# First full raw-Bass kernel: grouped-query causal attention with RoPE and three-way bf16 operand splits, a pipelined row-max bank plan, post-layernorm, and a top-2-of-8 expert layer

A Trainium2 kernel in raw Bass, reviewed for correctness before it was run.

## The reference

~~~python
import numpy as np
import jax
import jax.numpy as jnp
def _softmax(x, axis=-1):
    return jax.nn.softmax(x, axis=axis)
def _gelu(x):
    return jax.nn.gelu(x, approximate=True)
def _silu(x):
    return jax.nn.silu(x)
def _sigmoid(x):
    return jax.nn.sigmoid(x)
def _layernorm(x, axis=-1, eps=1e-05):
    m = jnp.mean(x, axis=axis, keepdims=True)
    v = jnp.var(x, axis=axis, keepdims=True)
    return (x - m) / jnp.sqrt(v + eps)
def _scatter_add(tgt, idx, src, axis=0):
    return tgt.at[idx].add(src)
def _segment_sum(src, seg, n):
    return jax.ops.segment_sum(src, seg, n)
kernel_name = 'mk_seq_postln_d1_jaxref_r8_ef3ef9'
def setup_inputs(seed: int=0):
    np.random.seed(seed)
    _w = jnp.asarray
    def _L0_attn_setup():
        import jax, jax.numpy as jnp
        import numpy as np
        HIDDEN = 512
        NHQ = 32
        NHKV = 8
        HEAD_DIM = HIDDEN // NHQ
        THETA = 10000.0
        def _rope(x, theta_base):
            b, h, s, d = x.shape
            inv_freq = 1.0 / theta_base ** (jnp.arange(0, d, 2, dtype=jnp.float32)[:d // 2] / d)
            freqs = jnp.arange(s, dtype=jnp.float32)[:, None] * inv_freq[None, :]
            cos = jnp.cos(freqs).astype(x.dtype)
            sin = jnp.sin(freqs).astype(x.dtype)
            x1, x2 = (x[..., :d // 2], x[..., d // 2:])
            return jnp.concatenate([x1 * cos - x2 * sin, x2 * cos + x1 * sin], axis=-1)
        key = jax.random.key(seed)
        ks = jax.random.split(key, 5)
        std = 1.0 / np.sqrt(HIDDEN)
        x = jax.random.normal(ks[0], (2, 256, HIDDEN), dtype=jnp.float32)
        Wq = jax.random.normal(ks[1], (HIDDEN, HIDDEN), dtype=jnp.float32) * std
        Wk = jax.random.normal(ks[2], (HIDDEN, NHKV * HEAD_DIM), dtype=jnp.float32) * std
        Wv = jax.random.normal(ks[3], (HIDDEN, NHKV * HEAD_DIM), dtype=jnp.float32) * std
        Wo = jax.random.normal(ks[4], (HIDDEN, HIDDEN), dtype=jnp.float32) * std
        return {'x': x, 'Wq': Wq, 'Wk': Wk, 'Wv': Wv, 'Wo': Wo}
    _L0_attn_in = _L0_attn_setup()
    def _L0_ffn_setup():
        import jax, jax.numpy as jnp
        import numpy as np
        TOP_K = 2
        key = jax.random.key(seed)
        k0, k1, k2 = jax.random.split(key, 3)
        B, S, D, H, E = (4, 256, 512, 512, 8)
        sc = 1.0 / np.sqrt(D).astype(np.float32)
        x = jax.random.normal(k0, (B, S, D), dtype=jnp.float32)
        W_gate = jax.random.normal(k1, (D, E), dtype=jnp.float32) * sc
        b_gate = jnp.zeros((E,), dtype=jnp.float32)
        W_e = jax.random.normal(k2, (E, D, H), dtype=jnp.float32) * sc
        b_e = jnp.zeros((E, H), dtype=jnp.float32)
        return {'x': x, 'W_gate': W_gate, 'b_gate': b_gate, 'W_e': W_e, 'b_e': b_e}
    _L0_ffn_in = _L0_ffn_setup()
    _d = {'L0_attn_x': _L0_attn_in['x'], 'L0_attn_Wq': _L0_attn_in['Wq'], 'L0_attn_Wk': _L0_attn_in['Wk'], 'L0_attn_Wv': _L0_attn_in['Wv'], 'L0_attn_Wo': _L0_attn_in['Wo'], 'L0_ffn_W_gate': _L0_ffn_in['W_gate'], 'L0_ffn_b_gate': _L0_ffn_in['b_gate'], 'L0_ffn_W_e': _L0_ffn_in['W_e'], 'L0_ffn_b_e': _L0_ffn_in['b_e']}
    _x0 = _d['L0_attn_x']
    _d['L0_attn_x'] = jax.random.normal(jax.random.fold_in(jax.random.key(seed), 1), (2, 1024, 512), dtype=_x0.dtype)
    del _x0
    return _d
def reference(L0_attn_x, L0_attn_Wq, L0_attn_Wk, L0_attn_Wv, L0_attn_Wo, L0_ffn_W_gate, L0_ffn_b_gate, L0_ffn_W_e, L0_ffn_b_e):
    def _L0_attn_ref(x, Wq, Wk, Wv, Wo):
        import jax, jax.numpy as jnp
        import numpy as np
        HIDDEN = 512
        NHQ = 32
        NHKV = 8
        HEAD_DIM = HIDDEN // NHQ
        THETA = 10000.0
        def _rope(x, theta_base):
            b, h, s, d = x.shape
            inv_freq = 1.0 / theta_base ** (jnp.arange(0, d, 2, dtype=jnp.float32)[:d // 2] / d)
            freqs = jnp.arange(s, dtype=jnp.float32)[:, None] * inv_freq[None, :]
            cos = jnp.cos(freqs).astype(x.dtype)
            sin = jnp.sin(freqs).astype(x.dtype)
            x1, x2 = (x[..., :d // 2], x[..., d // 2:])
            return jnp.concatenate([x1 * cos - x2 * sin, x2 * cos + x1 * sin], axis=-1)
        b, s, _ = x.shape
        q_per_kv = NHQ // NHKV
        q = (x @ Wq).reshape(b, s, NHQ, HEAD_DIM).transpose(0, 2, 1, 3)
        k = (x @ Wk).reshape(b, s, NHKV, HEAD_DIM).transpose(0, 2, 1, 3)
        v = (x @ Wv).reshape(b, s, NHKV, HEAD_DIM).transpose(0, 2, 1, 3)
        q = _rope(q, THETA)
        k = _rope(k, THETA)
        qg = q.reshape(b, NHKV, q_per_kv, s, HEAD_DIM)
        scores = jnp.einsum('bkgqd,bkmd->bkgqm', qg, k) / np.sqrt(HEAD_DIM)
        causal = jnp.tril(jnp.ones((s, s), dtype=bool))
        scores = jnp.where(causal, scores, -jnp.inf)
        attn = jax.nn.softmax(scores, axis=-1)
        out = jnp.einsum('bkgqm,bkmd->bkgqd', attn, v)
        out = out.reshape(b, NHQ, s, HEAD_DIM).transpose(0, 2, 1, 3).reshape(b, s, HIDDEN)
        return out @ Wo
    def _L0_ffn_ref(x, W_gate, b_gate, W_e, b_e):
        import jax, jax.numpy as jnp
        import numpy as np
        TOP_K = 2
        logits = x @ W_gate + b_gate
        _, top_idx = jax.lax.top_k(logits, TOP_K)
        y_all = jax.nn.relu(jnp.einsum('bsd,edh->bseh', x, W_e) + b_e)
        y = jnp.take_along_axis(y_all, top_idx[..., None], axis=2)
        return y.mean(axis=2)
    x = L0_attn_x
    x = _layernorm(x + _L0_attn_ref(x, L0_attn_Wq, L0_attn_Wk, L0_attn_Wv, L0_attn_Wo), axis=-1)
    x = _layernorm(x + _L0_ffn_ref(x, L0_ffn_W_gate, L0_ffn_b_gate, L0_ffn_W_e, L0_ffn_b_e), axis=-1)
    return x
_drawn_inputs = setup_inputs
def setup_inputs(seed=0):
    import zlib
    import numpy as np
    out = dict(_drawn_inputs(seed))
    spreads = {'L0_ffn_b_gate': (0.0, 0.1), 'L0_ffn_b_e': (0.0, 0.1)}
    factors = {}
    for name, (base, spread) in spreads.items():
        noise = np.random.default_rng([zlib.crc32(name.encode()), seed]).standard_normal(out[name].shape)
        drawn = base * np.exp(spread * noise) if base else spread * noise
        out[name] = jnp.asarray(drawn.astype(out[name].dtype))
    for name, factor in factors.items():
        out[name] = (out[name] * factor).astype(out[name].dtype)
    return out
~~~

## The kernel

A first version; none has passed the check yet.

The kernel computes the whole block in three phases with hand-placed semaphores. It projects and rotates q and k and splits each into three bf16 parts in DRAM. It then runs 16 (batch, kv-head) units whose scores come from 96 part rows plus three rows carrying the negated row maximum. While one unit's scores, exponentials and weighted sums run, the next unit's row maxima and the output transposes share two PSUM banks under a static plan. A last loop over 16 token tiles does the output projection, both layernorms, the routing and the eight experts.

~~~python
from contextlib import ExitStack
import concourse.bass as bass
from concourse import mybir
F32 = mybir.dt.float32
BF16 = mybir.dt.bfloat16
U32 = mybir.dt.uint32
ALU = mybir.AluOpType
ACT = mybir.ActivationFunctionType
AX = mybir.AxisListType
P = 128
B, S, D = 2, 1024, 512
T = B * S
HQ, HKV, DH = 32, 8, 16
G = HQ // HKV
HALF = DH // 2
E = 8
KC = D // P
QT = S // P
CH = 512
NCHUNK = T // CH
UNITS = B * HKV
SCALE = DH ** -0.5
EPS = 1e-5
MASKED = -3.0e38
QPART = [0, 0, 1, 0, 1, 2]
KPART = [0, 1, 0, 2, 1, 0]
ROWS = len(QPART) * DH
MROW = ROWS
RING = 3
LOADS = 13
STEPS = [(0, kb) for kb in range(4)] + [(1, kb) for kb in range(8)]
NSTEP = len(STEPS)
DIAG = [s for s, (half, kb) in enumerate(STEPS) if kb * P >= half * CH]
VW = 32
def step_cols(s):
    half, kb = STEPS[s]
    return max(kb * P - half * CH, 0)
def q_col(h, q):
    return (q // CH * G + h) * CH + q % CH
def max_uses():
    uses = [[], []]
    for qt in range(QT):
        half, rem = qt // 4, qt % 4
        if half:
            for h in range(G):
                uses[1].append(([(h, qt, 0, CH, 0)], 0))
        n = (rem + 1) * P
        per = {1: 4, 2: 2, 3: 1, 4: 1}[rem + 1]
        for h0 in range(0, G, per):
            uses[half].append(([(h0 + a, qt, half * CH, n, a * n) for a in range(per)], half))
    return uses
MAXUSES = max_uses()
def bank_plan(with_out, with_max):
    seq = []
    if with_max:
        seq = [("mx", 0, u) for u in range(len(MAXUSES[0]))]
        b = [("mx", 1, u) for u in range(len(MAXUSES[1]))]
        seq += b[:3] + [("mt", 0)] + b[3:] + [("mt", 1)]
    if with_out:
        seq.insert(min(2, len(seq)), ("ot", 1, 1))
        seq.insert(min(28, len(seq)), ("ot", 0, 0))
    per = -(-len(seq) * 10 // NSTEP) / 10
    steps = [[] for _ in range(NSTEP)]
    for k, use in enumerate(seq):
        s = min(int(k / per), NSTEP - 1)
        if use == ("ot", 0, 0):
            s = max(s, 8)
        steps[s].append((k, use))
    return seq, steps
SEQ, SEQ_STEPS = bank_plan(True, True)
SEQ_LAST, LAST_STEPS = bank_plan(True, False)
PRO = [u for u in SEQ if u[0] != "ot"]
NUSE, NPRO = len(SEQ), len(PRO)
assert NUSE % 2 == 0 and NPRO % 2 == 0
OT_A = SEQ.index(("ot", 0, 0))
OT_B = SEQ.index(("ot", 1, 1))
MT_AT = [SEQ.index(("mt", 0)), SEQ.index(("mt", 1))]
MT_PRO = [PRO.index(("mt", 0)), PRO.index(("mt", 1))]
LAST_B = SEQ_LAST.index(("ot", 1, 1))
MX_END = [[k for k, u in enumerate(seq) if u[:2] == ("mx", 0)][-1] for seq in (PRO, SEQ)]
def layer(nc, xT, x, wq, wk, wv, wo, wg, bg, we, be, cos, sin, ksin, out):
    ctx = ExitStack()
    with ctx:
        def sb(name, shape, dt):
            return ctx.enter_context(nc.sbuf_tensor(name, shape, dt))
        def sem(name):
            return ctx.enter_context(nc.semaphore(name))
        q_parts = nc.dram_tensor("q_parts", [3, 2, UNITS * HALF, 2, G, CH], BF16, kind="Internal").ap()
        k_parts = nc.dram_tensor("k_parts", [3, 2, UNITS * HALF, S], BF16, kind="Internal").ap()
        attn = sb("attn", [P, (UNITS + 1) * CH + P * 4], F32)
        x_ch = attn[:, 0:2 * KC * CH].rearrange("p (b k t) -> p b k t", b=2, k=KC)
        arena = sb("arena", [P, E * KC * D], F32)
        q_ring = arena[:, 0:6144].bitcast(BF16).rearrange("p (r n) -> p r n", r=RING)
        v_all = arena[:, 6144:10240]
        probs = arena[:, 10240:16384].rearrange("p (b h t) -> p b h t", b=3, h=G)
        we_sb = arena[:, :].rearrange("p (e k n) -> p e k n", e=E, k=KC)
        k_ring = sb("k_ring", [P, RING, S], BF16)
        v_ring = sb("v_ring", [P, RING, QT * VW], F32)
        rope_t = probs[:, 0:2]
        roped = probs[:, 2].rearrange("p (b a) t -> p b a t", b=2)
        resid = sb("resid", [P, 2, 2, CH], F32)
        parts = sb("parts", [P, 2, 3, 2, CH], BF16)
        wq_sb = sb("wq_sb", [P, KC, D], F32)
        wk_sb = sb("wk_sb", [P, KC, P], F32)
        wv_sb = sb("wv_sb", [P, KC, P], F32)
        cos_sb = sb("cos_sb", [P, S], F32)
        sin_sb = sb("sin_sb", [P, S], F32)
        ksin_sb = sb("ksin_sb", [P, S], F32)
        ident = sb("ident", [P, P], F32)
        identb = sb("identb", [P, P], BF16)
        mask = sb("mask", [P, G, P], BF16)
        o_sb = sb("o_sb", [P, 2, CH], F32)
        rden = sb("rden", [P, 2, 16], F32)
        pmax = sb("pmax", [P, 16, 2], F32)
        nmax = sb("nmax", [P, 2, 16], F32)
        nres = sb("nres", [P, 2, 2, 16], F32)
        nparts = sb("nparts", [P, 2, 48], BF16)
        mt_sb = sb("mt_sb", [48, 2, P], BF16)
        wo_sb = sb("wo_sb", [P, KC, D], F32)
        wg_sb = sb("wg_sb", [P, KC, E], F32)
        be_sb = sb("be_sb", [1, E, D], F32)
        bg_sb = sb("bg_sb", [P, E], F32)
        eidx = sb("eidx", [P, E], F32)
        ones = sb("ones", [1, P], F32)
        eps_sb = sb("eps_sb", [P, 1], F32)
        a_tok = sb("a_tok", [P, D], F32)
        a_T = sb("a_T", [P, KC, P], F32)
        x_T = sb("x_T", [P, KC, P], F32)
        x_res = sb("x_res", [P, D], F32)
        z = sb("z", [P, D], F32)
        x1 = sb("x1", [P, D], F32)
        act_e = sb("act_e", [P, 2, D], F32)
        acc = sb("acc", [P, D], F32)
        y_out = sb("y_out", [P, D], F32)
        stat = sb("stat", [P, 2, 6], F32)
        mv = sb("mv", [P, 2, 2], F32)
        rstd = sb("rstd", [P, 2, 2], F32)
        logit = sb("logit", [P, E], F32)
        top = sb("top", [P, 8], F32)
        topi = sb("topi", [P, 8], U32)
        topf = sb("topf", [P, 8], F32)
        gate = sb("gate", [P, 2, E], F32)
        st = ctx.enter_context(nc.psum_tensor("st", [P, G, CH], F32))
        ot = ctx.enter_context(nc.psum_tensor("ot", [P, 2, CH], F32))
        sm = ctx.enter_context(nc.psum_tensor("sm", [P, 2, CH], F32))
        w_loaded = sem("w_loaded")
        x_loaded = [sem(f"x_loaded{p}") for p in range(2)]
        proj_ready = sem("proj_ready")
        v_ready = sem("v_ready")
        v_kept = sem("v_kept")
        rope_mul = sem("rope_mul")
        rope_sum = sem("rope_sum")
        part0 = sem("part0")
        res0 = sem("res0")
        part1 = sem("part1")
        part2 = sem("part2")
        stored = [sem(f"stored{p}") for p in range(2)]
        const_ready = sem("const_ready")
        const_step = sem("const_step")
        loaded = [sem(f"loaded{r}") for r in range(RING)]
        sm_ready = sem("sm_ready")
        sm_free = sem("sm_free")
        nmax_ready = sem("nmax_ready")
        nsplit = sem("nsplit")
        nparts_ready = sem("nparts_ready")
        mrow_set = [sem(f"mrow_set{h}") for h in range(2)]
        st_ready = sem("st_ready")
        exp_done = sem("exp_done")
        masked = sem("masked")
        pv_done = sem("pv_done")
        o_kept = sem("o_kept")
        alone = sem("alone")
        dve_own = sem("dve_own")
        attn_done = sem("attn_done")
        w3_loaded = sem("w3_loaded")
        we_loaded = sem("we_loaded")
        a_ready = sem("a_ready")
        tr_ready = sem("tr_ready")
        tr_kept = sem("tr_kept")
        xr_loaded = sem("xr_loaded")
        y_ready = sem("y_ready")
        own3 = sem("own3")
        var_ready = sem("var_ready")
        std_ready = sem("std_ready")
        x1_ready = sem("x1_ready")
        logit_ready = sem("logit_ready")
        gate_ready = sem("gate_ready")
        e_ready = sem("e_ready")
        relu_done = sem("relu_done")
        acc_done = sem("acc_done")
        y_done = sem("y_done")
        y_stored = sem("y_stored")
        block = ctx.enter_context(nc.Block())
        NPART = 6 * 16
        def rope_units():
            return [(3 * p + u, p, u) for p in range(2) for u in range(3)]
        @block.sync
        def _(sp):
            for t, src in ((wq_sb, wq), (wk_sb, wk), (wv_sb, wv)):
                sp.dma_start(t[:, :, :], src.rearrange("(k p) n -> p k n", p=P)).then_inc(w_loaded, 16)
            for t, src in ((cos_sb, cos), (sin_sb, sin), (ksin_sb, ksin)):
                sp.dma_start(t[:, :], src).then_inc(w_loaded, 16)
            for c in range(NCHUNK):
                if c >= 2:
                    sp.wait_ge(v_ready, c - 1)
                sp.dma_start(x_ch[:, c % 2], xT[:, c * CH:(c + 1) * CH].rearrange("(k p) t -> p k t", p=P)
                             ).then_inc(x_loaded[c % 2], 16)
            sp.dma_start(wo_sb[:, :, :], wo.rearrange("(k p) n -> p k n", p=P)).then_inc(w3_loaded, 16)
            sp.dma_start(wg_sb[:, :, :], wg.rearrange("(k p) n -> p k n", p=P)).then_inc(w3_loaded, 16)
            sp.dma_start(be_sb[:, :, :], be.rearrange("(a e) n -> a e n", a=1)).then_inc(w3_loaded, 16)
            sp.dma_start(bg_sb[:, :], bg.rearrange("(a e) -> a e", a=1).to_broadcast([P, E])).then_inc(w3_loaded, 16)
            def load_unit(n, r):
                for g in range(len(QPART)):
                    rows = slice(g * DH, (g + 1) * DH)
                    src = q_parts[QPART[g], :, bass.ds(n * HALF, HALF)].rearrange("a d x h s -> a d (x h s)")
                    sp.dma_start(q_ring[rows, r], src).then_inc(loaded[r], 16)
                    sp.dma_start(k_ring[rows, r], k_parts[KPART[g], :, bass.ds(n * HALF, HALF)]).then_inc(loaded[r], 16)
                sp.dma_start(v_ring[:, r], v_all[:, bass.ds(n * QT * VW, QT * VW)]).then_inc(loaded[r], 16)
            def max_rows(n, r, mt_at, base):
                for half in range(2):
                    sp.wait_ge(sm_free, base + mt_at[half] + 1)
                    dst = q_ring[MROW:MROW + 3, r, half * G * CH:(half + 1) * G * CH].rearrange("k (c t) -> k c t", t=P)
                    sp.dma_start(dst, mt_sb[:, half, :]).then_inc(mrow_set[half], 16)
            for p in range(2):
                sp.wait_ge(stored[p], 16 + NPART * 6)
            sp.wait_ge(v_kept, NCHUNK + 2)
            for n in range(RING):
                load_unit(n, n)
            max_rows(0, 0, MT_PRO, 0)
            def unit(n, r, load):
                max_rows(n + 1, (r + 1) % RING, MT_AT, NPRO + n * NUSE)
                if load:
                    sp.wait_ge(pv_done, n * NSTEP + NSTEP + 3)
                    load_unit(n + RING, r)
            with sp.Fori(0, 4) as i:
                for k in range(RING):
                    unit(i * RING + k, k, True)
            unit(12, 0, True)
            unit(13, 1, False)
            unit(14, 2, False)
            sp.wait_ge(attn_done, 1)
            sp.dma_start(we_sb[:, :, :, :], we.rearrange("e (k p) n -> p e k n", p=P)).then_inc(we_loaded, 16)
            with sp.Fori(0, T // P) as t:
                sp.wait_ge(y_done, t + 1)
                sp.dma_start(x_res[:, :], x[bass.ds(t * P, P), :]).then_inc(xr_loaded, 16)
                sp.wait_ge(y_done, t + 2)
                sp.dma_start(out[bass.ds(t * P, P), :], y_out[:, :]).then_inc(y_stored, 16)
            sp.wait_ge(y_stored, 16 * (T // P) + 16)
        @block.gpsimd
        def _(pool):
            pool.memset(ident[:, :], 0.0).then_inc(const_step, 1)
            pool.memset(identb[:, :], 0.0).then_inc(const_step, 1)
            pool.memset(mask[:, :, :], 0.0).then_inc(const_step, 1)
            pool.wait_ge(const_step, 3)
            for m in (ident, identb):
                pool.affine_select(out=m[:, :], in_=m[:, :], compare_op=ALU.not_equal, fill=1.0, base=0,
                                   pattern=[[-1, P]], channel_multiplier=1).then_inc(const_ready, 1)
            pool.affine_select(out=mask[:, :, :], in_=mask[:, :, :], compare_op=ALU.is_ge, fill=MASKED,
                               base=0, pattern=[[0, G], [-1, P]], channel_multiplier=1).then_inc(const_ready, 1)
            pool.memset(v_all[:, :], 1.0).then_inc(const_ready, 1)
            pool.iota(eidx[:, :], pattern=[[1, E]], base=0, channel_multiplier=0,
                      allow_small_or_imprecise_dtypes=True).then_inc(const_ready, 1)
            with pool.Fori(0, B) as b:
                for u6, p, u in rope_units():
                    U = b * 6 + u6
                    par = u6 % 2
                    pool.wait_ge(rope_mul, U + 1 + 3)
                    pool.wait_ge(part0, U + 1)
                    pool.wait_ge(res0, U + 1)
                    a = rope_t[:, par]
                    if u < 2:
                        pool.tensor_tensor(roped[:, par, 0], a[:, 0], a[:, 1], ALU.subtract)
                        pool.tensor_tensor(roped[:, par, 1], a[:, 2], a[:, 3], ALU.add).then_inc(rope_sum, 1)
                    else:
                        pool.tensor_tensor(roped[:, par, 0], a[:, 0], a[:, 1], ALU.add).then_inc(rope_sum, 1)
            def settle():
                pool.sem_inc(alone, 1)
            def split_max(half, m, seen):
                pool.wait_ge(*seen)
                settle()
                nm = nmax[:, half]
                c = m * 4
                pool.tensor_copy(nparts[:, half, 0:16], nm).then_inc(nsplit, 1)
                pool.wait_ge(nsplit, c + 1)
                pool.tensor_tensor(nres[:, half, 0], nm, nparts[:, half, 0:16], ALU.subtract).then_inc(nsplit, 1)
                pool.wait_ge(nsplit, c + 2)
                settle()
                pool.tensor_copy(nparts[:, half, 16:32], nres[:, half, 0]).then_inc(nsplit, 1)
                pool.wait_ge(nsplit, c + 3)
                pool.tensor_tensor(nres[:, half, 1], nres[:, half, 0], nparts[:, half, 16:32], ALU.subtract
                                   ).then_inc(nsplit, 1)
                pool.wait_ge(nsplit, c + 4)
                settle()
                pool.tensor_copy(nparts[:, half, 32:48], nres[:, half, 1]).then_inc(nparts_ready, 1)
            split_max(0, 0, (sm_free, MX_END[0] + 1))
            split_max(1, 1, (nmax_ready, 1))
            def unit(n, with_max):
                split_after = {}
                if with_max:
                    for half in range(2):
                        at = [s for s in range(NSTEP) for _, use in SEQ_STEPS[s] if use[:2] == ("mx", half)][-1]
                        split_after[min(at, NSTEP - 1)] = half
                for s in range(NSTEP):
                    if s in DIAG:
                        pool.wait_ge(exp_done, n * (2 * NSTEP) + 2 * s + 2 + 2)
                        settle()
                        d = probs[:, s % 3, :, 0:P]
                        pool.affine_select(out=d, in_=d, compare_op=ALU.is_ge, fill=0.0, base=0,
                                           pattern=[[0, G], [1, P]], channel_multiplier=-1).then_inc(masked, 1)
                    if s in split_after:
                        half = split_after[s]
                        split_max(half, n * 2 + 2 + half,
                                  (nmax_ready, n + 2) if half else (sm_free, NPRO + n * NUSE + MX_END[1] + 1))
            with pool.Fori(0, (UNITS - 1) // RING) as i:
                for k in range(RING):
                    unit(i * RING + k, True)
            unit(UNITS - 1, False)
            pool.wait_ge(attn_done, 1)
            with pool.Fori(0, B) as b:
                with pool.Fori(0, QT) as qt:
                    t = b * QT + qt
                    pool.wait_ge(y_done, t + 1)
                    settle()
                    src = attn[:, bass.ds(CH + b * (HKV * CH) + qt * 64, HKV * CH)].rearrange("p (j c) -> p j c", c=CH)
                    pool.tensor_copy(a_tok[:, :].rearrange("p (j c) -> p j c", c=64), src[:, :, 0:64]
                                     ).then_inc(a_ready, 1)
        @block.scalar
        def _(act):
            act.sem_inc(part0, 2)
            act.sem_inc(part1, 2)
            for p in range(2):
                act.sem_inc(stored[p], 16)
            act.sem_inc(exp_done, 2)
            act.sem_inc(o_kept, 2)
            def store_parts(b, p, u, par):
                s0 = p * CH
                for k in range(3):
                    for a in range(2):
                        if u < 2:
                            dst = q_parts[k, a, bass.ds(b * 64 + u * 32, 32), p].rearrange("r h s -> h r s")
                            src = parts[:, par, k, a, :]
                        else:
                            dst = k_parts[k, a, bass.ds(b * 64, 64), s0:s0 + CH]
                            src = parts[a * 64:(a + 1) * 64, par, k, 0, :]
                        act.dma_start(dst, src).then_inc(stored[par], 16)
            act.sem_inc(v_kept, 2)
            act.wait_ge(const_ready, 9)
            with act.Fori(0, B) as b:
                for u6, p, u in rope_units():
                    U = b * 6 + u6
                    par = u6 % 2
                    w = 2 if u < 2 else 1
                    act.wait_ge(rope_sum, U + 1 + 2)
                    act.wait_ge(stored[par], (b * 3 + u6 // 2) * NPART + 16)
                    nc.scalar.activation(parts[:, par, 0, 0:w], roped[:, par, 0:w], ACT.Copy).then_inc(part0, 1)
                    if u == 2:
                        act.wait_ge(v_ready, b * 2 + p + 1)
                        dst = v_all[:, bass.ds(b * (HKV * QT * VW), HKV * QT * VW)].rearrange(
                            "p (j t c) -> p t j c", j=HKV, t=QT)[:, 4 * p:4 * p + 4, :, 0:DH]
                        for t in range(4):
                            src = sm[:, p, t * P:(t + 1) * P].rearrange("p (j c) -> p j c", c=DH)
                            ins = nc.scalar.activation(dst[:, t], src, ACT.Copy)
                        ins.then_inc(v_kept, 1)
                    act.wait_ge(res0, U + 1 + 2)
                    nc.scalar.activation(parts[:, par, 1, 0:w], resid[:, par, 0:w], ACT.Copy).then_inc(part1, 1)
                    act.wait_ge(part0, U + 1 + 2)
                    act.wait_ge(part1, U + 1 + 2)
                    act.wait_ge(part2, U + 1)
                    store_parts(b, p, u, par)
            def keep_out(half, n):
                nc.scalar.activation(o_sb[:, half], ot[:, half], ACT.Copy).then_inc(o_kept, 1)
            def unit(n, out_at):
                for s in range(NSTEP):
                    c0 = step_cols(s)
                    w = CH - c0
                    for hp in range(2):
                        act.wait_ge(st_ready, n * (2 * NSTEP) + 2 * s + hp + 1)
                        act.wait_ge(pv_done, n * NSTEP + s + 1)
                        nc.scalar.activation(probs[:, s % 3, 2 * hp:2 * hp + 2, 0:w], st[:, 2 * hp:2 * hp + 2, 0:w],
                                             ACT.Exp, scale=SCALE).then_inc(exp_done, 1)
                    if s == 6:
                        act.wait_ge(pv_done, n * NSTEP + 4 + 3)
                        act.wait_ge(sm_ready, NPRO + n * NUSE - NUSE + OT_A + 1)
                        keep_out(0, n)
                act.wait_ge(pv_done, n * NSTEP + NSTEP + 3)
                act.wait_ge(sm_ready, NPRO + n * NUSE + out_at + 1)
                keep_out(1, n)
            with act.Fori(0, (UNITS - 1) // RING) as i:
                for k in range(RING):
                    unit(i * RING + k, OT_B)
            unit(UNITS - 1, LAST_B)
            with act.Fori(0, T // P) as t:
                for which, dst in enumerate((a_T, x_T)):
                    act.wait_ge(tr_ready, t * 2 + which + 1)
                    nc.scalar.activation(dst[:, :, :].rearrange("p k n -> p (k n)"), sm[:, 0], ACT.Copy).then_inc(tr_kept, 1)
                    if which == 0:
                        act.wait_ge(var_ready, t * 2 + 1)
                        nc.scalar.activation(rstd[:, 0, 0:1], mv[:, 0, 1:2], ACT.Sqrt, bias=eps_sb[:, 0:1]
                                             ).then_inc(std_ready, 1)
                act.wait_ge(gate_ready, t + 1)
                for e in range(E):
                    act.wait_ge(e_ready, t * E + e + 1)
                    act.wait_ge(acc_done, t * E + e + 1)
                    nc.scalar.activation(act_e[:, e % 2], st[:, e % 4], ACT.Relu, scale=gate[:, 0, e:e + 1]
                                         ).then_inc(relu_done, 1)
                act.wait_ge(var_ready, t * 2 + 2)
                nc.scalar.activation(rstd[:, 1, 0:1], mv[:, 1, 1:2], ACT.Sqrt, bias=eps_sb[:, 0:1]
                                     ).then_inc(std_ready, 1)
        @block.vector
        def _(dve):
            dve.sem_inc(rope_mul, 3)
            dve.sem_inc(rope_sum, 2)
            dve.sem_inc(res0, 2)
            nc.vector.memset(k_ring[MROW:P, :, :], 1.0).then_inc(const_ready, 1)
            nc.vector.memset(o_sb[:, :, :], 1.0).then_inc(const_ready, 1)
            nc.vector.memset(ones[:, :], 1.0).then_inc(const_ready, 1)
            nc.vector.memset(eps_sb[:, :], EPS).then_inc(const_ready, 1)
            def products(b, u6, p, u):
                U = b * 6 + u6
                par = u6 % 2
                dve.wait_ge(proj_ready, U + 1)
                dve.wait_ge(rope_sum, U + 1)
                t = rope_t[:, par]
                s0 = p * CH
                c, si, ks = (m[:, s0:s0 + CH] for m in (cos_sb, sin_sb, ksin_sb))
                if u < 2:
                    x1_, x2_ = st[:, 2 * u], st[:, 2 * u + 1]
                    nc.vector.tensor_tensor(t[:, 0], x1_, c, ALU.mult)
                    nc.vector.tensor_tensor(t[:, 1], x2_, si, ALU.mult)
                    nc.vector.tensor_tensor(t[:, 2], x2_, c, ALU.mult)
                    nc.vector.tensor_tensor(t[:, 3], x1_, si, ALU.mult).then_inc(rope_mul, 1)
                else:
                    kk = ot[:, p]
                    nc.vector.tensor_tensor(t[:, 0], kk, c, ALU.mult)
                    nc.vector.tensor_tensor(t[0:64, 1], kk[64:128], ks[64:128], ALU.mult)
                    nc.vector.tensor_tensor(t[64:128, 1], kk[0:64], ks[0:64], ALU.mult).then_inc(rope_mul, 1)
            def residual(b, u6, p, u):
                U = b * 6 + u6
                par, w = u6 % 2, 2 if u < 2 else 1
                dve.wait_ge(part0, U + 1 + 2)
                dve.wait_ge(part1, U + 1)
                nc.vector.tensor_tensor(resid[:, par, 0:w], roped[:, par, 0:w], parts[:, par, 0, 0:w], ALU.subtract
                                        ).then_inc(res0, 1)
            def last_part(b, u6, p, u):
                U = b * 6 + u6
                par, w = u6 % 2, 2 if u < 2 else 1
                dve.wait_ge(part1, U + 1 + 2)
                nc.vector.tensor_tensor(parts[:, par, 2, 0:w], resid[:, par, 0:w], parts[:, par, 1, 0:w], ALU.subtract
                                        ).then_inc(part2, 1)
            dve.wait_ge(w_loaded, 96)
            with dve.Fori(0, B) as b:
                us = rope_units()
                for k in range(len(us) + 2):
                    if k < len(us):
                        products(b, *us[k])
                    if 2 <= k:
                        last_part(b, *us[k - 2])
                    if 1 <= k <= len(us):
                        residual(b, *us[k - 1])
            def reduce_use(half, u, idx_par):
                blocks, chunk = MAXUSES[half][u]
                per, (h0, qt, _, n, _) = len(blocks), blocks[0]
                src = sm[:, idx_par, 0:per * n].rearrange("p (h n) -> p h n", n=n)
                rem = qt % 4
                if half == 0:
                    dst = nmax[:, 0, :].rearrange("p (h q) -> p h q", q=4)[:, h0:h0 + per, rem]
                    return nc.vector.tensor_reduce(dst, src, AX.X, ALU.max, negate=True)
                dst = pmax[:, :, chunk].rearrange("p (h q) -> p h q", q=4)[:, h0:h0 + per, rem]
                return nc.vector.tensor_reduce(dst, src, AX.X, ALU.max)
            def use_banks(n, seq, base, sent, own0):
                outs = 0
                for k, use in enumerate(seq):
                    par = k % 2
                    dve.wait_ge(sm_ready, base + k + 1)
                    if use[0] == "mx":
                        reduce_use(use[1], use[2], par).then_inc(sm_free, 1)
                        if use[1] == 1 and use[2] + 1 == len(MAXUSES[1]):
                            dve.wait_ge(sm_free, base + k + 1)
                            nc.vector.tensor_reduce(nmax[:, 1, :], pmax[:, :, :], AX.X, ALU.max, negate=True
                                                    ).then_inc(nmax_ready, 1)
                    elif use[0] == "mt":
                        if sent is not None:
                            dve.wait_ge(mrow_set[use[1]], sent * 16)
                        bank = sm[:, par].bitcast(BF16)
                        nc.vector.tensor_copy(mt_sb[:, use[1], :], bank[0:48, 0:P]).then_inc(sm_free, 1)
                    else:
                        _, half, back = use
                        slot = (n + 1 - back) * CH + half * 256
                        o_t = sm[:, par].rearrange("p (q c) -> p q c", c=VW)
                        nc.vector.reciprocal(rden[:, half, :], o_t[:, :, DH]).then_inc(dve_own, 1)
                        outs += 1
                        dve.wait_ge(dve_own, own0 + outs)
                        nc.vector.tensor_tensor(attn[:, bass.ds(slot, 256)].rearrange("p (q c) -> p q c", c=DH),
                                                o_t[:, :, 0:DH], rden[:, half, :].unsqueeze(2).to_broadcast([P, 16, DH]),
                                                ALU.mult).then_inc(sm_free, 1)
            dve.wait_ge(v_kept, NCHUNK + 2)
            use_banks(0, PRO, 0, None, 0)
            with dve.Fori(0, (UNITS - 1) // RING) as i:
                for k in range(RING):
                    n = i * RING + k
                    use_banks(n, SEQ, NPRO + n * NUSE, n + 1, n * 2)
            use_banks(UNITS - 1, SEQ_LAST + [("ot", 1, 0)], NPRO + (UNITS - 1) * NUSE, None, (UNITS - 1) * 2)
            dve.wait_ge(sm_free, NPRO + (UNITS - 1) * NUSE + len(SEQ_LAST) + 1)
            dve.sem_inc(attn_done, 1)
            dve.sem_inc(y_done, 1)
            dve.sem_inc(y_stored, 16)
            dve.sem_inc(relu_done, 4)
            dve.sem_inc(acc_done, 2)
            dve.wait_ge(w3_loaded, 64)
            OWN = 12
            def normed(t, which, dst, own):
                nc.vector.bn_stats(stat[:, which], z[:, :]).then_inc(own3, 1)
                dve.wait_ge(own3, own + 1)
                dve.sem_inc(alone, 1)
                nc.vector.bn_aggr(mv[:, which], stat[:, which]).then_inc(var_ready, 1)
                dve.wait_ge(std_ready, t * 2 + which + 1)
                nc.vector.reciprocal(rstd[:, which, 1:2], rstd[:, which, 0:1]).then_inc(own3, 1)
                dve.wait_ge(own3, own + 2)
                return nc.vector.tensor_scalar(dst[:, :], z[:, :], mv[:, which, 0:1], rstd[:, which, 1:2],
                                               ALU.subtract, ALU.mult)
            with dve.Fori(0, T // P) as t:
                o = t * OWN
                dve.wait_ge(y_ready, t + 1)
                dve.wait_ge(xr_loaded, t * 16 + 16)
                nc.vector.tensor_tensor(z[:, :], sm[:, 1], x_res[:, :], ALU.add).then_inc(own3, 1)
                dve.wait_ge(own3, o + 1)
                normed(t, 0, x1, o + 1).then_inc(x1_ready, 1)
                dve.wait_ge(logit_ready, t + 1)
                nc.vector.tensor_tensor(logit[:, :], ot[:, 0, 0:E], bg_sb[:, :], ALU.add).then_inc(own3, 1)
                dve.wait_ge(own3, o + 4)
                dve.sem_inc(alone, 1)
                nc.vector.max(top[:, :], logit[:, :]).then_inc(own3, 1)
                dve.wait_ge(own3, o + 5)
                dve.sem_inc(alone, 1)
                nc.vector.max_index(topi[:, :], top[:, :], logit[:, :]).then_inc(own3, 1)
                dve.wait_ge(own3, o + 6)
                nc.vector.tensor_copy(topf[:, :], topi[:, :]).then_inc(own3, 1)
                dve.wait_ge(own3, o + 7)
                nc.vector.tensor_scalar(gate[:, 1, :], eidx[:, :], topf[:, 0:1], 0.5, ALU.is_equal, ALU.mult).then_inc(own3, 1)
                nc.vector.tensor_scalar(logit[:, :], eidx[:, :], topf[:, 1:2], 0.5, ALU.is_equal, ALU.mult).then_inc(own3, 1)
                dve.wait_ge(own3, o + 9)
                nc.vector.tensor_tensor(gate[:, 0, :], gate[:, 1, :], logit[:, :], ALU.add).then_inc(gate_ready, 1)
                for e in range(E):
                    dve.wait_ge(relu_done, t * E + e + 1 + 4)
                    if e == 0:
                        nc.vector.tensor_copy(acc[:, :], act_e[:, 0]).then_inc(acc_done, 1)
                    else:
                        dve.wait_ge(acc_done, t * E + e + 2)
                        nc.vector.tensor_tensor(acc[:, :], acc[:, :], act_e[:, e % 2], ALU.add).then_inc(acc_done, 1)
                dve.wait_ge(acc_done, t * E + E + 2)
                nc.vector.tensor_tensor(z[:, :], x1[:, :], acc[:, :], ALU.add).then_inc(own3, 1)
                dve.wait_ge(own3, o + 10)
                dve.wait_ge(y_stored, t * 16 + 16)
                normed(t, 1, y_out, o + 10).then_inc(y_done, 1)
        @block.tensor
        def _(pe):
            pe.sem_inc(pv_done, 3)
            pe.wait_ge(w_loaded, 96)
            with pe.Fori(0, B) as b:
                for p in range(2):
                    pe.wait_ge(x_loaded[p], b * 16 + 16)
                    for u in range(3):
                        pe.wait_ge(rope_mul, b * 6 + 3 * p + u + 1)
                        outs = [(st[:, 2 * u + a], wq_sb, (2 * u + a) * P) for a in range(2)] if u < 2 else [(ot[:, p], wk_sb, 0)]
                        for dst, w, col in outs:
                            for k in range(KC):
                                ins = nc.tensor.matmul(dst, w[:, k, col:col + P], x_ch[:, p, k], start=k == 0, stop=k == KC - 1)
                        ins.then_inc(proj_ready, 1)
                    pe.wait_ge(v_kept, b * 2 + p + 1)
                    for t in range(4):
                        for k in range(KC):
                            ins = nc.tensor.matmul(sm[:, p, t * P:(t + 1) * P], x_ch[:, p, k, t * P:(t + 1) * P],
                                                   wv_sb[:, k], start=k == 0, stop=k == KC - 1)
                    ins.then_inc(v_ready, 1)
            def bank_use(use, par, n, r, base_k, halves):
                if not isinstance(base_k, int) or base_k >= 2:
                    pe.wait_ge(sm_free, base_k - 1)
                if use[0] == "mx":
                    blocks, chunk = MAXUSES[use[1]][use[2]]
                    per, m = len(blocks), blocks[0][3]
                    diag = chunk == use[1]
                    if diag:
                        out = sm[:, par, 0:per * m].rearrange("p (h n) -> p h n", n=m)[:, :, m - P:m]
                        nc.tensor.matmul(out, identb[:, :], mask[:, 0:per, :], start=True, stop=False, skip_group_check=True)
                    for h, qt, k0, w, col in blocks:
                        ins = nc.tensor.matmul(sm[:, par, col:col + w], q_ring[0:ROWS, r, q_col(h, qt * P):q_col(h, qt * P) + P],
                                               k_ring[0:ROWS, r, k0:k0 + w], start=not diag, stop=True, skip_group_check=True)
                elif use[0] == "mt":
                    pe.wait_ge(nparts_ready, halves + use[1] + 1)
                    pe.sem_inc(alone, 1)
                    ins = nc.tensor.transpose(sm[:, par].bitcast(BF16)[0:48, 0:P], nparts[:, use[1], :], identb[:, :])
                else:
                    _, half, back = use
                    pe.wait_ge(o_kept, 2 + n * 2 + (0 if back else 1 + half))
                    for q in range(4):
                        ins = nc.tensor.transpose(sm[:, par, q * P:(q + 1) * P], o_sb[:, half, q * P:(q + 1) * P], ident[:, :])
                ins.then_inc(sm_ready, 1)
            def scores(n, r, s):
                half, kb = STEPS[s]
                c0 = step_cols(s)
                if s == 0:
                    pe.wait_ge(mrow_set[0], n * 16 + 16)
                if s == 4:
                    pe.wait_ge(mrow_set[1], n * 16 + 16)
                for hp in range(2):
                    pe.wait_ge(exp_done, n * (2 * NSTEP) + 2 * s + hp + 1)
                    for h in (2 * hp, 2 * hp + 1):
                        ins = nc.tensor.matmul(st[:, h, 0:CH - c0], k_ring[0:MROW + 3, r, kb * P:(kb + 1) * P],
                                               q_ring[0:MROW + 3, r, q_col(h, half * CH) + c0:q_col(h, half * CH) + CH],
                                               start=True, stop=True)
                    ins.then_inc(st_ready, 1)
            def weigh(n, r, s):
                half, kb = STEPS[s]
                c0 = step_cols(s)
                if kb == 0:
                    pe.wait_ge(o_kept, n * 2 + 1 + half)
                if s in DIAG:
                    pe.wait_ge(masked, n * len(DIAG) + DIAG.index(s) + 1)
                else:
                    pe.wait_ge(exp_done, n * (2 * NSTEP) + 2 * s + 2 + 2)
                last = kb == (3, 7)[half]
                for h in range(G):
                    ins = nc.tensor.matmul(ot[32 * h:32 * h + 32, half, c0:CH], v_ring[:, r, kb * VW:(kb + 1) * VW],
                                           probs[:, s % 3, h, 0:CH - c0], start=kb == 0, stop=last, skip_group_check=True)
                ins.then_inc(pv_done, 1)
            def unit(n, r, i, seq, steps, next_loads):
                base = NPRO + n * NUSE
                if next_loads is not None:
                    pe.wait_ge(*next_loads)
                for s in range(NSTEP):
                    scores(n, r, s)
                    for k, use in steps[s]:
                        if use != ("mt", 1):
                            bank_use(use, k % 2, n, (r + 1) % RING, base + k, n * 2 + 2)
                    if s:
                        weigh(n, r, s - 1)
                weigh(n, r, NSTEP - 1)
                if ("mt", 1) in seq:
                    bank_use(("mt", 1), MT_AT[1] % 2, n, (r + 1) % RING, base + MT_AT[1], n * 2 + 2)
            pe.wait_ge(const_ready, 9)
            pe.wait_ge(rope_mul, NCHUNK * 3 + 3)
            pe.wait_ge(v_kept, NCHUNK + 2)
            pe.wait_ge(loaded[0], LOADS * 16)
            for k, use in enumerate(PRO):
                bank_use(use, k % 2, 0, 0, k, 0)
            with pe.Fori(0, (UNITS - 1) // RING) as i:
                for k in range(RING):
                    unit(i * RING + k, k, i, SEQ, SEQ_STEPS,
                         (loaded[(k + 1) % RING], (i + (k + 1) // RING) * (LOADS * 16) + LOADS * 16))
            unit(UNITS - 1, 0, None, SEQ_LAST, LAST_STEPS, None)
            k = len(SEQ_LAST)
            bank_use(("ot", 1, 0), k % 2, UNITS - 1, 0, NPRO + (UNITS - 1) * NUSE + k, 0)
            pe.wait_ge(w3_loaded, 64)
            pe.wait_ge(attn_done, 1)
            pe.wait_ge(we_loaded, 16)
            with pe.Fori(0, T // P) as t:
                pe.wait_ge(a_ready, t + 1)
                for k in range(KC):
                    ins = nc.tensor.transpose(sm[:, 0, k * P:(k + 1) * P], a_tok[:, k * P:(k + 1) * P], ident[:, :])
                ins.then_inc(tr_ready, 1)
                pe.wait_ge(tr_kept, t * 2 + 1)
                for k in range(KC):
                    ins = nc.tensor.matmul(sm[:, 1], a_T[:, k], wo_sb[:, k], start=k == 0, stop=k == KC - 1)
                ins.then_inc(y_ready, 1)
                pe.wait_ge(x1_ready, t + 1)
                for k in range(KC):
                    ins = nc.tensor.transpose(sm[:, 0, k * P:(k + 1) * P], x1[:, k * P:(k + 1) * P], ident[:, :])
                ins.then_inc(tr_ready, 1)
                pe.wait_ge(tr_kept, t * 2 + 2)
                for k in range(KC):
                    ins = nc.tensor.matmul(ot[:, 0, 0:E], x_T[:, k], wg_sb[:, k], start=k == 0, stop=k == KC - 1)
                ins.then_inc(logit_ready, 1)
                for e in range(E):
                    pe.wait_ge(relu_done, t * E + e + 1)
                    nc.tensor.matmul(st[:, e % 4], ones[:, :], be_sb[:, e, :], start=True, stop=False)
                    for k in range(KC):
                        ins = nc.tensor.matmul(st[:, e % 4], x_T[:, k], we_sb[:, e, k], start=False, stop=k == KC - 1)
                    ins.then_inc(e_ready, 1)
def kernel(L0_attn_x, L0_attn_Wq, L0_attn_Wk, L0_attn_Wv, L0_attn_Wo, L0_ffn_W_gate, L0_ffn_b_gate, L0_ffn_W_e, L0_ffn_b_e):
    import numpy as np
    import concourse.bacc as bacc
    from concourse.bass_utils import run_bass_kernel_spmd
    x = np.asarray(L0_attn_x).reshape(T, D)
    wq = np.asarray(L0_attn_Wq).reshape(D, 2, 4, G, 2, HALF).transpose(0, 1, 4, 3, 2, 5).reshape(D, D)
    wk = np.asarray(L0_attn_Wk).reshape(D, HKV, 2, HALF).transpose(0, 2, 1, 3).reshape(D, HKV * DH)
    inv = (1.0 / np.float32(10000.0) ** (np.arange(0, DH, 2, dtype=np.float32) / np.float32(DH))).astype(np.float32)
    ang = np.tile((np.arange(S, dtype=np.float32)[:, None] * inv[None, :]).T, (P // HALF, 1))
    cos, sin = np.cos(ang), np.sin(ang)
    ksin = np.where(np.arange(P)[:, None] < 64, sin, -sin)
    data = {
        "xT": x.T, "x": x, "wq": wq, "wk": wk, "wv": L0_attn_Wv, "wo": L0_attn_Wo, "wg": L0_ffn_W_gate,
        "bg": L0_ffn_b_gate, "we": L0_ffn_W_e, "be": L0_ffn_b_e, "cos": cos, "sin": sin, "ksin": ksin,
    }
    nc = bacc.Bacc("TRN2", target_bir_lowering=False, num_devices=1)
    arrays, args = {}, []
    for name, a in data.items():
        a = np.ascontiguousarray(a)
        arrays[name] = a
        args.append(nc.dram_tensor(name, a.shape, mybir.dt.from_np(a.dtype), kind="ExternalInput").ap())
    out = nc.dram_tensor("out", [T, D], F32, kind="ExternalOutput").ap()
    layer(nc, *args, out)
    r = run_bass_kernel_spmd(nc, [arrays], core_ids=[0])
    return np.asarray(r.results[0]["out"]).reshape(B, S, D)
~~~

## The check

The check is the build for the chip, then a run in the instruction-level simulator with its race detector on. The run must end, and the outputs must be finite and agree with the reference within bounds. The ways it can end:

A. it passes
B. a data race: two accesses to the same memory (SBUF, PSUM or DRAM) that nothing orders, a PSUM bank conflict among them
C. a semaphore race: a wait that different increments can meet, or an increment or clear that is not ordered with a wait and can change what the wait sees
D. deadlock or hang: instructions wait on each other for ever, whether the build finds the cycle, the simulator stops, or the run times out
E. NaN or inf turns up in an output or on the way
F. wrong values: finite, but they differ from the reference by more than the check allows
G. a read of memory that was never written or still holds another tile's data, or an access out of bounds
H. the build refuses the kernel: no space, an operand or instruction that the hardware rules do not allow, or a check of the builder such as low-precision accumulation
I. the chip stops the program with an error

## The review, before the run

**Space.** The SBUF tensors sum to about 209,940 bytes per partition. The Trainium skill's SBUF page leaves about 208 KiB (212,992), so they fit. `st`, `ot` and `sm` take exactly 8 banks.

**Phase 1.**
- Preloads of 3, 2, 2 and 2 on `rope_mul`, `rope_sum`, `part0` and `res0` give the right reuse distances. PE index U needs product U-3, which frees `st[:, 2u]`; `rope_t[par]` needs sum U-2.
- The DVE order products(k), last_part(k-2), residual(k-1) has no cycle. Act's unit k-1 needs `part2` of k-2, which is issued before residual(k-1) waits.
- `stored[par]` receives 6 DMAs × 16 = 96 per use, and `(b * 3 + u6 // 2) * NPART + 16` waits for the full batch. The final wait, 16 + 6·96, matches.
- `x_ch` aliases `attn`, and `rope_t`/`roped` alias `probs`. Their last readers are ordered by `v_kept`, `rope_sum` and `res0` before phase 2 writes.
- `const_ready`: 5 from GpSimd plus 4 from DVE is 9.

**Bank plan.** There are 11 + 27 max uses, so NPRO = 40 and NUSE = 42. Both are even, so `k % 2` agrees across units.
- SEQ places `ot(1,1)` at 2, `mt0` at 15, `ot(0,0)` at 28 and `mt1` at 41. `mt1` is deferred past the last weigh and is last in the sequence, so `sm_ready` order holds.
- `wait_ge(sm_free, base_k - 1)` means use k-2 has been drained, so PE and DVE never meet in one `sm` bank.
- `mt0` runs in step 4. Its split needs use 11 (step 3) and exp(3), neither of which depends on weigh(3). `mt1` needs use 40 (step 11). Neither wait closes a cycle.

**Units.**
- `exp_done` (+2), `pv_done` (+3) and `o_kept` (+2) free `st` pairs, the three `probs` slots and the `ot` halves exactly. 12 steps is a multiple of 3.
- `masked` gets 8 per unit, which agrees with `n * len(DIAG)`.
- Slot 0 is loaded for units 0, 3, …, 15: 6 × 208 = 1248, the last value waited for. A slot is refilled only after `pv_done` of its unit.
- `mt_sb` is rewritten only after `mrow_set` reaches `sent * 16`.
- In unit 0 the `ot(1,1)` use transposes `o_sb` while it still holds its memset to 1.0. The result lands in the spare slot 0 of `attn`, so there is no NaN.

**PSUM bits.** The diagonal mask matmul starts the bank and the q·k matmul follows with `start=False`. It adds on the mask columns and overwrites the rest, as the Trainium skill's PSUM page states for trn2. The weigh groups sit in four different quadrants.

**Layout.**
- Weight permutation, RoPE halves, `ksin` signs, the QPART/KPART pairs and the `(h q)` order of max rows against `q_col` all agree.
- `attn` column `(n+1)*512 + qt*64 + h*16 + c` matches the GpSimd gather, whose furthest slice ends at 9152 of 9216.

**Phase 3.**
- `own3` counts 12 per tile, which is OWN, and each same-engine read-after-write has its wait.
- `attn_done` follows DVE's own `sm_free` wait, so the expert weights overwrite `arena` only after the last reader.
- `relu_done` (+4), `acc_done` (+2) and `y_stored` (+16) match 4 banks, 2 `act_e` slots and one `y_out`.
- Scaling by the 0.5 gate before Relu is exact, since the gate is not negative.

**Numerics.** Exponent arguments above the diagonal stay small and are zeroed by `affine_select`. MASKED is finite in bf16. Errors near 1e-6 rarely flip a top-2 choice.

**Least trust.** The DMAs pair APs of different rank: `q_ring[rows, r]` [16, 4096] against [2, 8, 4096], `parts` [128, 512] against [4, 32, 512], and `mt_sb` [48, 128] against [3, 16, 128]. Element order agrees in each, and no SBUF side steps partitions in a later dimension, so only a strict shape check would refuse them. Second is preloading DMA semaphores with `sem_inc(stored[p], 16)`, where the Trainium skill's DMA page asks for 0 at first use. Every wait still accounts for the 16.

Chances: A 0.60, B 0.07, C 0.05, D 0.05, E 0.02, F 0.07, G 0.02, H 0.11, I 0.01.

Forecast: A

## The result

The version passed the check.

## Why

One run is shown, and it passed. No earlier try and no run with a part left out is shown. The reasons below therefore come from counting in the code, and every slip named is not run.

**The two `sm` banks.** PE writes use k and DVE drains it. `pe.wait_ge(sm_free, base_k - 1)` means that use k-2, the last one in the same bank, has been drained. Bank choice is `k % 2` within a unit, and NPRO = 40 and NUSE = 42 are even, so alternation carries over from unit to unit. With an odd NUSE, the last use of one unit and the first of the next would share a bank with no wait between them. The `assert` guards this.

**Moved use.** The code takes `("mt", 1)` out of its step and issues it after the last `weigh`. It is entry 41 of 42, so PE still issues uses in the order in which DVE counts `sm_ready`. If another entry followed it in SEQ, the two orders would differ.

**`st` and `probs`.** `pv_done` starts at 3, so `act.wait_ge(pv_done, n * NSTEP + s + 1)` requires the weigh three steps back, the last reader of slot `s % 3`. Twelve steps is a multiple of three, so slots line up across units. PE program order covers this slot as well, because the scores of step s are issued after the weigh of step s-2. A preload of 4 would break `keep_out(1, n)`, whose wait would pass before the unit's last weigh. `exp_done` starts at 2, which ties each `st` pair to the exponential of the previous step.

**Max rows.** `dve.wait_ge(mrow_set[use[1]], sent * 16)` holds back the rewrite of `mt_sb` until the earlier DMA has read it. PE waits for `mrow_set` at steps 0 and 4, before the scores that use those rows. `nmax` and `nparts` are safe too: DVE rewrites `nmax` only after draining the transpose that followed the earlier split, and GpSimd starts a new split only after those later maxima.

**Aliased memory.** `x_ch` lies inside `attn`, the RoPE scratch inside `probs`, and the expert weights over the whole `arena`. The waits on `v_kept`, on `rope_sum` and `res0`, and on `attn_done` respectively separate the old readers from the new writers. Starting the expert load without that wait could overwrite live ring slots and probabilities.

**First unit.** `ot(1,1)` runs before any output exists. It transposes `o_sb`, which is set to 1.0, and its result goes to the spare slot 0. Without that memset it would read unwritten memory.

**PSUM accumulation.** The mask matmul starts the bank, and the q·k matmul with `start=not diag` adds on the mask columns and overwrites the others. Starting again there would have lost the mask.

**Phase 3.** `own3` rises by 12 per tile, equal to OWN, and the preloads of 4, 2 and 16 match four banks, two `act_e` slots and one `y_out`.

The pass shows that the rank-mismatched DMAs build and deliver usable data. It does not show whether the `alone` increments, which nothing waits on, are needed. Nor does it show whether all six part pairs are needed, or how far the outputs were from the bounds.

## On a chip

A simulator pass leaves open whether preloading DMA semaphores, as in `act.sem_inc(stored[p], 16)` and `dve.sem_inc(y_stored, 16)`, behaves the same on the chip; the DMA page cited in the review asks for zero at first DMA use. Near-ties in the top-2 choice could also fall differently if the chip rounds differently. The first rests on that skill page and the code, the second on the code alone, and no chip run is shown.

## The review in hindsight

The forecast was right. The deciding step was working out the bank plan as numbers: 11 + 27 max uses, NPRO = 40, NUSE = 42, and `mt1` last at 41. Those numbers show that bank parity and the `sm_ready` order survive the deferred use and the unit boundary, which is where a plan of this kind would most likely break. Tracing each preload to a reuse distance closed most of the other suspicions.

The two places it trusted least did no harm in this run: the DMAs between access patterns of different rank, and the preloaded DMA semaphores. It rightly weighed the first as a build risk, after checking element order and partition steps.

One real gap is that it passed over the reuse of `nmax` and `nparts` between units. Both are rewritten in every unit that computes new maxima, without a wait written for that purpose. They hold through longer chains: `nparts_ready`, DVE and PE program order, and `sm_ready`, `sm_free` and `nmax_ready`. Rows 96 to 98 of `q_ring`, which it did not name, are covered by the `pv_done` wait that SP makes before refilling the same slot, earlier in its program order. It also did not mention the `alone` increments.

## What to carry to other kernels

When a static plan shares a few PSUM banks among uses, list the uses with their indices. Check that the count per loop trip keeps the bank rotation in step, and that any use issued out of its place keeps the order that the consumer counts. Turn each semaphore preload into a reuse distance and compare it with the number of slots. For a buffer rewritten in every trip without a wait of its own, write out the whole chain from its last reader to the next write.
